# A change to a kernel

A Trainium2 kernel in Tile. Each change is traced through the code before it is run; then its result is given, and at the end why.

## The inputs

The reference program's inputs, by name, type and shape:

~~~text
x: float32 [16, 48, 48, 96]
L0_conv_in_proj_w: float32 [384, 96]
L0_conv_conv_w: float32 [3, 3, 1, 192]
L0_conv_conv_b: float32 [192]
L0_conv_x_proj_w: float32 [4, 38, 192]
L0_conv_dt_proj_w: float32 [4, 192, 6]
L0_conv_dt_proj_b: float32 [4, 192]
L0_conv_A_log: float32 [4, 192, 16]
L0_conv_Ds: float32 [4, 192]
L0_conv_out_proj_w: float32 [96, 192]
L0_conv_e1_w: float32 [384, 192]
L0_conv_e1_b: float32 [384]
L0_conv_bn1_g: float32 [384]
L0_conv_bn1_b: float32 [384]
L0_conv_bn1_m: float32 [384]
L0_conv_bn1_v: float32 [384]
L0_conv_e2_w: float32 [3, 3, 1, 384]
L0_conv_e2_b: float32 [384]
L0_conv_bn2_g: float32 [384]
L0_conv_bn2_b: float32 [384]
L0_conv_bn2_m: float32 [384]
L0_conv_bn2_v: float32 [384]
L0_conv_e3_w: float32 [96, 384]
L0_conv_e3_b: float32 [96]
L0_conv_se1_w: float32 [48, 96]
L0_conv_se1_b: float32 [48]
L0_conv_se2_w: float32 [96, 48]
L0_conv_se2_b: float32 [96]
L0_ffn_W1: float32 [384, 96]
L0_ffn_b1: float32 [384]
L0_ffn_W2: float32 [96, 384]
L0_ffn_b2: float32 [96]
L1_conv_in_proj_w: float32 [384, 96]
L1_conv_conv_w: float32 [192, 1, 3, 3]
L1_conv_conv_b: float32 [192]
L1_conv_x_proj_w: float32 [4, 38, 192]
L1_conv_dt_proj_w: float32 [4, 192, 6]
L1_conv_dt_proj_b: float32 [4, 192]
L1_conv_A_logs: float32 [768, 16]
L1_conv_Ds: float32 [768]
L1_conv_out_norm_g: float32 [192]
L1_conv_out_norm_b: float32 [192]
L1_conv_out_proj_w: float32 [96, 192]
L1_ffn_W1: float32 [384, 96]
L1_ffn_b1: float32 [384]
L1_ffn_W2: float32 [96, 384]
L1_ffn_b2: float32 [96]
~~~

## The kernel

This version passes the check below. Parts that the changes do not touch are left out, as marked.

~~~python
# ... lines 1 to 5 stand in the diff
from concourse import mybir
from concourse._compat import with_exitstack
# ... lines 8 to 14 stand in the diff
AX = mybir.AxisListType
NB = 16
HW = 48
L = HW * HW
DM = 96
DI = 192
NS = 16
DR = 6
NT = L // 128
HID = 384
PW = HW + 2
SUB = 384
CH = 2 * SUB
NCH = L // CH
ND = 32
NG = 4
GROUPS = NS // NG
STEPS = 2 * NCH * 12 * GROUPS
SHARE = (1, 0, 0, 0)
_P = np.arange(128)
KK = np.stack([np.zeros(128, int), (_P >= 64).astype(int), np.ones(128, int)])
DD = np.stack([_P, np.where(_P < 64, 128 + _P, _P), np.where(_P < 64, _P, 64 + _P)])
DB = 128 + _P % 64
class Pack:
    def __init__(self):
        self.at, self.n, self.parts = {}, 0, []
    def add(self, name, a):
        a = np.asarray(a)
        a = a.reshape(a.shape[0], -1)
        self.at[name] = (self.n, a.shape[1], a.shape[0])
        self.n += a.shape[1]
        self.parts.append(a)
    def array(self):
        out = np.zeros((128, self.n), np.float32)
        for (at, width, rows), a in zip(self.at.values(), self.parts):
            out[:rows, at : at + width] = a
        return out
def pack_scan(pk, t, in_proj_w, conv_w, conv_b, x_proj_w, dt_proj_w, dt_proj_b, a_log, ds, out_w):
# ... lines 53 to 55 left out
    pk.add(t + "wza", wt[:, DI : DI + 128])
    pk.add(t + "wzb", wt[:, DI + 128 :])
    pk.add(t + "cw", np.concatenate([conv_w[:128], conv_w[DB]], 1))
    pk.add(t + "cb", np.stack([conv_b[:128], conv_b[DB]], 1))
    wbc = np.zeros((128, 3, 4, NS, 2), np.float32)
    wdt = np.zeros((128, 3, 4, DR), np.float32)
    dtw = np.zeros((4, DR, 2, 3, 128), np.float32)
    vec = np.zeros((128, 2, 3), np.float32)
    dsv = np.zeros((128, 2, 3), np.float32)
    al = np.zeros((ND, NG, 2, 3, 4, GROUPS), np.float32)
    for pair in range(2):
        for j in range(3):
            k = 2 * pair + KK[j]
            rows = x_proj_w[k, :, DD[j]]
            for kk in range(2):
                on = KK[j] == kk
                wdt[on, j, 2 * pair + kk] = rows[on, :DR]
                wbc[on, j, 2 * pair + kk, :, 0] = rows[on, DR : DR + NS]
                wbc[on, j, 2 * pair + kk, :, 1] = rows[on, DR + NS :]
                dtw[2 * pair + kk, :, pair, j, on] = dt_proj_w[k, DD[j]][on]
            vec[:, pair, j] = dt_proj_b[k, DD[j]]
            dsv[:, pair, j] = ds[k, DD[j]]
            rates = a_log[k, DD[j]].reshape(4, ND, GROUPS, NG)
            al[:, :, pair, j] = rates.transpose(1, 3, 0, 2)
    pk.add(t + "wbc", wbc)
    pk.add(t + "wdt", wdt)
    pk.add(t + "dtw", dtw.reshape(4 * DR, -1))
    pk.add(t + "dtb", vec)
    pk.add(t + "ds", dsv)
# ... lines 85 to 89 left out
def folds():
    f = np.zeros((ND, NG, 4, 4, ND), np.float32)
    for i in range(4):
        for d in range(ND):
            f[d, :, i, i, d] = 1.0
    return f.reshape(128, 4 * 128)
def sub(ap):
    return ap.rearrange("p (q f) -> p q f", f=SUB)
def img(ap, w=HW):
    return ap.rearrange("p (h w) -> p h w", w=w)
def swapped(ap):
    return ap.rearrange("p (w h) -> p h w", h=HW)
NQ = L // SUB
PQ = SUB // HW
TQ = SUB // 128
class Net:
    def __init__(self, ctx, tc, wpack, at, b2, ffw):
        self.tc, self.nc = tc, tc.nc
        nc = self.nc
        pool = lambda name, **kw: ctx.enter_context(tc.tile_pool(name=name, **kw))
        self.const = pool("const", bufs=1)
        self.dram = pool("dram", bufs=1, space=bass.MemoryType.DRAM)
        self.small = pool("small", bufs=2)
# ... lines 113 to 120 stand in the diff
        self.w = self.const.tile([128, wpack.shape[1]], F32, name="wpack_sb")
        self.at = at
        half = wpack.shape[1] // 2
        nc.sync.dma_start(self.w[:, :half], wpack[:, :half])
        nc.scalar.dma_start(self.w[:, half:], wpack[:, half:])
        self.ident = self.const.tile([128, 128], F32, name="ident")
        make_identity(nc, self.ident)
        self.ones = self.const.tile([128, 128], F32, name="ones")
        nc.vector.memset(self.ones, 1.0)
        self.eps = {}
        for e in (1e-6, 1e-5):
            self.eps[e] = self.const.tile([128, 1], F32, name=f"eps{len(self.eps)}")
            nc.vector.memset(self.eps[e], e)
        self.a, self.skip = {}, {}
        for t in ("l0", "l1"):
            a = self.const.tile([128, 2 * 12 * GROUPS], F32, name=t + "_a")
            nc.scalar.activation(a, self.get(t + "al"), AF.Exp)
# ... lines 138 to 140 left out
            dv = self.get(t + "ds")
# ... lines 142 to 146 left out
        for t, bias in (("bn1", "e1b"), ("bn2", "e2b")):
            s = self.const.tile([128, 3], F32, name=t + "_s")
            nc.scalar.activation(s, self.get(t + "v"), AF.Sqrt, bias=self.eps[1e-5])
            nc.vector.reciprocal(s, s)
            nc.vector.tensor_tensor(s, s, self.get(t + "g"), ALU.mult)
            b = self.const.tile([128, 3], F32, name=t + "_b")
            nc.vector.tensor_tensor(b, self.get(bias), self.get(t + "m"), ALU.subtract)
            nc.vector.tensor_tensor(b, b, s, ALU.mult)
            nc.vector.tensor_tensor(b, b, self.get(t + "b"), ALU.add)
            self.bn[t] = (s, b)
        self.ow1 = {}
        for v, name in (("g", "ong"), ("b", "onb")):
            for i, half in enumerate("ab"):
                n = (128, 64)[i]
                o = self.const.tile([n, DM], F32, name=f"ow{half}{v}")
                nc.vector.tensor_scalar_mul(o, self.get("l1ow" + half), self.get(name)[:n, i : i + 1])
                self.ow1[v, half] = o
        self.ff = {}
        for i, t in enumerate(("l0", "l1")):
            st = self.bigt([128, HID + 3 * DM], "st")
            nc.sync.dma_start(st, ffw[:, i])
            w8 = self.const.tile([128, HID + 3 * DM], F8, name=t + "_w8")
            nc.vector.tensor_copy(w8, st, saturate=False)
            b8 = self.small.tile([128, 3], F8, name="b8")
            nc.vector.tensor_copy(b8, self.get(t + "b1"), saturate=False)
            b1 = self.const.tile([128, 3], F32, name=t + "_b1")
            nc.vector.tensor_copy(b1, b8)
            b2s = self.small.tile([128, DM], F32, name="b2s")
            nc.scalar.dma_start(b2s, b2[i : i + 1, :].broadcast_to([128, DM]))
            b28 = self.small.tile([128, DM], F8, name="b28")
            nc.vector.tensor_copy(b28, b2s, saturate=False)
            b2q = self.const.tile([128, DM], F16, name=t + "_b2")
            nc.vector.tensor_copy(b2q, b28)
            self.ff[t] = (w8, b1, b2q)
        self.taps = {}
        for name, w, at in (
# ... lines 183 to 189 left out
        ):
            dg = self.one.tile([128, 9, 128], F32, name="dg")
            for k in range(9):
                nc.vector.tensor_scalar_mul(dg[:, k, :], self.ident, self.get(w)[:, at + k : at + k + 1])
            d = self.dram.tile([128, 9 * 128], F32, name="taps_" + name)
            nc.sync.dma_start(d, dg.rearrange("p k m -> p (k m)"))
            self.taps[name] = d
        self.s = []
        for i in range(2):
            d = lambda name, shape: self.dram.tile(shape, F32, name=f"{name}_{i}")
            self.s.append(
                {
                    "x": d("x", [128, NT * DM]),
                    "xt": d("xt", [DM, L]),
                    "u": [d(f"u{j}", [128, L]) for j in range(3)],
                    "y": [d(f"y{j}", [128, L]) for j in range(3)],
                    "bc": d("bc", [4 * NS, NCH * 2 * CH]),
# ... lines 207 to 213 stand in the diff
    def bigt(self, shape, name, dt=F32):
# ... lines 215 to 252 stand in the diff
        p = self.bigt([128, PW * PW], name)
        nc.gpsimd.memset(p[:, : PW + 1], 0.0)
        sides = p[:, PW - 1 : PW - 1 + PW * (PW - 1)].rearrange("p (r w) -> p r w", w=PW)
        nc.gpsimd.memset(sides[:, :, 0:2], 0.0)
        nc.gpsimd.memset(p[:, PW * (PW - 1) :], 0.0)
# ... lines 258 to 268 stand in the diff
                nc.tensor.matmul(
                    img(o[:, :SUB]),
                    lhsT=dg[:, k, :],
                    rhs=img(p, PW)[:, PQ * q + i : PQ * q + i + PQ, j : j + HW],
# ... lines 273 to 315 stand in the diff
                    nc.scalar.activation(
                        swapped(u[2][64:])[:, PQ * q : PQ * q + PQ, :],
                        img(o[64:, :SUB]),
# ... lines 319 to 421 stand in the diff
                        lhsT=self.skip[t][:, j, :] if pair == 0 else self.ident,
                        rhs=first[:, q * SUB : (q + 1) * SUB],
# ... lines 424 to 491 stand in the diff
        s1, b1 = self.bn["bn1"]
# ... lines 493 to 546 stand in the diff
                for k, (y, w) in enumerate(terms):
                    nc.tensor.matmul(
                        o[:, i * DM : (i + 1) * DM],
                        lhsT=y[:, at : at + 128],
                        rhs=w,
# ... lines 552 to 557 stand in the diff
                nc.vector.tensor_tensor(xq, o[:, : TQ * DM], xq, ALU.add)
            else:
                for i in range(TQ):
                    at = TQ * q + i
                    nc.vector.scalar_tensor_tensor(
                        xq[:, i, :],
                        o[:, i * DM : (i + 1) * DM],
                        scale[:, at : at + 1],
                        xq[:, i, :],
# ... lines 567 to 589 stand in the diff
                nc.tensor.matmul(
                    o[:, i : i + 1],
                    lhsT=sq[:, i * 128 : (i + 1) * 128],
                    rhs=self.ones[: sq.shape[0], 0:1],
                    start=(k == 0),
# ... lines 595 to 602 stand in the diff
    def feed_forward(self, t, x):
        nc = self.nc
# ... lines 605 to 656 stand in the diff
        yield from self.before("l1", s, x)
    def final(self, i, out):
        nc, s = self.nc, self.s[i]
        ya, yb = yield from self.merge(s)
# ... lines 661 to 683 stand in the diff
    net = Net(ctx, tc, wpack, at, b2, ffw)
# ... lines 685 to 703 stand in the diff
        ("l0", i["L0_conv_conv_w"].reshape(9, DI).T, "A_log", "Ds"),
        ("l1", i["L1_conv_conv_w"].reshape(DI, 9), "A_logs", "Ds"),
    ):
        g = lambda n: i[f"L{t[1]}_conv_{n}"]
        pack_scan(
            pk,
            t,
            g("in_proj_w"),
            cw,
            g("conv_b"),
            g("x_proj_w"),
            g("dt_proj_w"),
            g("dt_proj_b"),
            g(al).reshape(4, DI, NS),
            g(ds).reshape(4, DI),
            g("out_proj_w"),
        )
        pk.add(t + "b1", cols(i[f"L{t[1]}_ffn_b1"]))
    g = lambda n: i[f"L0_conv_{n}"]
    for t in ("bn1", "bn2"):
        for v in "gbmv":
            pk.add(t + v, cols(g(f"{t}_{v}")))
    pk.add("e1b", cols(g("e1_b")))
    pk.add("e2b", cols(g("e2_b")))
    pk.add("e1a", g("e1_w").T[:128])
    pk.add("e1c", g("e1_w").T[128:])
    pk.add("e2w", g("e2_w").reshape(9, 3, 128).transpose(2, 1, 0))
    pk.add("e3w", g("e3_w").T.reshape(3, 128, DM).transpose(1, 0, 2))
# ... lines 732 to 740 left out
    for k in range(2):
        ffw[:DM, k, :HID] = i[f"L{k}_ffn_W1"].T
        ffw[:, k, HID:] = i[f"L{k}_ffn_W2"].T.reshape(3, 128, DM).transpose(1, 0, 2).reshape(128, 3 * DM)
    b2 = np.stack([i["L0_ffn_b2"], i["L1_ffn_b2"]])
    return pk, ffw, b2
def kernel(**inputs):
    import concourse.bacc as bacc
    from concourse.bass_utils import run_bass_kernel_spmd
    i = {k: np.asarray(v) for k, v in inputs.items()}
    pk, ffw, b2 = packed(i)
    x = np.ascontiguousarray(i["x"]).reshape(NB, L, DM)
    arrays = {
        "in_x_dram": x,
        "in_wpack_dram": pk.array(),
        "in_b2_dram": b2,
        "in_ffw_dram": ffw,
        "in_fold_dram": folds(),
    }
    nc = bacc.Bacc("TRN2", target_bir_lowering=False, num_devices=1)
    ap = {
        n: nc.dram_tensor(n, a.shape, mybir.dt.from_np(a.dtype), kind="ExternalInput").ap()
        for n, a in arrays.items()
    }
    out = nc.dram_tensor("out_0_dram", (NB, L, DM), F32, kind="ExternalOutput").ap()
    with tile.TileContext(nc) as tc:
        metaformer_kernel(
# ... lines 767 to 769 left out
            pk.at,
# ... lines 771 to 776 left out
    return r.results[0]["out_0_dram"].reshape(NB, HW, HW, DM)
~~~

## The check

Each version is built for the chip and then run in the instruction-level simulator with its race detector on. The run must end, and the outputs must be finite and agree with the reference within bounds. A version can fail by a data race, a semaphore race, a deadlock, NaN or inf, wrong values, a read of memory that it has not written, or a refusal by the build. The simulator fills memory that was never written with NaN and refuses most reads of bytes that still belong to an earlier tile. Tile gives a tile its slot at its first write; tiles of one tag take their slots in the order in which the code first writes them, while other ready work may be reordered; a deadlock over slots is found when the kernel is built.

## Change 1, to the kernel above

~~~diff
--- before.py
+++ after.py
@@ -1,5 +1,7 @@
+import collections
+import inspect
+import itertools
 from contextlib import ExitStack
-import ml_dtypes
 import numpy as np
 import concourse.bass as bass
 import concourse.tile as tile
@@ -8,7 +10,6 @@
 from concourse.masks import make_identity
 F32 = mybir.dt.float32
 F16 = mybir.dt.float16
-BF16 = mybir.dt.bfloat16
 F8 = mybir.dt.float8e5
 AF = mybir.ActivationFunctionType
 ALU = mybir.AluOpType
@@ -113,8 +114,7 @@
         self.sw = pool("sw", bufs=2)
         self.ps = pool("ps", bufs=2, space=bass.MemoryType.PSUM)
         self.psy = pool("psy", bufs=1, space=bass.MemoryType.PSUM)
-        self.xp = pool("xp", bufs=1)
-        self.big = pool("big", bufs=5)
+        self.big = pool("big", bufs=6)
         self.one = pool("one", bufs=1)
         self.work = pool("work", bufs=2)
         self.pq = pool("pq", bufs=2, space=bass.MemoryType.PSUM)
@@ -207,7 +207,6 @@
                     "dd": {(p, j): d(f"dd{p}{j}", [128, NCH * 2 * CH]) for p in range(2) for j in range(3)},
                 }
             )
-        self.turn = 0
     def get(self, name):
         at, width, rows = self.at[name]
         return self.w[:rows, at : at + width]
@@ -215,38 +214,81 @@
         return self.big.tile(shape, dt, name=name, tag="big")
     def pst(self, name="pst"):
         return self.pq.tile([128, 512], F32, name=name, tag="pq")
+    def piped(self, n, weight, *stages):
+        vals = [None] * n
+        for t in range(n + len(stages) - 1):
+            for k in reversed(range(len(stages))):
+                q = t - k
+                if 0 <= q < n:
+                    r = stages[k](q, vals[q])
+                    if inspect.isgenerator(r):
+                        r = yield from r
+                    vals[q] = r
+            yield weight if t < n else 1
+    def columns(self, weight, put, *terms):
+        nc = self.nc
+        def product(q, _):
+            o = self.pst()
+            for k, (w, y) in enumerate(terms):
+                nc.tensor.matmul(
+                    o[: w.shape[1], :SUB],
+                    lhsT=w,
+                    rhs=y[:, q * SUB : (q + 1) * SUB],
+                    start=(k == 0),
+                    stop=(k == len(terms) - 1),
+                )
+            return o
+        yield from self.piped(NQ, weight, product, put)
     def norm(self, x, eps):
         nc = self.nc
+        third = NT // 3
+        wide = [128, third, DM]
         m = self.small.tile([128, NT], F32, name="m")
         nc.vector.tensor_reduce(m, x, AX.X, ALU.add)
         nc.vector.tensor_scalar_mul(m, m, 1.0 / DM)
+        yield 3
         xm = self.bigt([128, NT, DM], "xm")
-        nc.gpsimd.tensor_tensor(xm, x, m.unsqueeze(2).broadcast_to([128, NT, DM]), ALU.subtract)
-        yield 6
+        for i in range(3):
+            at = slice(i * third, (i + 1) * third)
+            nc.gpsimd.tensor_tensor(
+                xm[:, at], x[:, at], m[:, at].unsqueeze(2).broadcast_to(wide), ALU.subtract
+            )
+            yield 2
+        yield 3
         sq = self.bigt([128, NT, DM], "sq")
         nc.scalar.activation(sq, xm, AF.Square)
+        yield 4
         s = self.small.tile([128, NT], F32, name="s")
         nc.vector.tensor_reduce(s, sq, AX.X, ALU.add)
-        yield 2
+        yield 3
         nc.scalar.activation(s, s, AF.Sqrt, bias=self.eps[eps], scale=1.0 / DM)
+        yield 5
         r = self.small.tile([128, NT], F32, name="r")
         nc.vector.reciprocal(r, s)
-        nc.gpsimd.tensor_tensor(xm, xm, r.unsqueeze(2).broadcast_to([128, NT, DM]), ALU.mult)
-        yield 4
+        yield 3
+        for i in range(3):
+            at = slice(i * third, (i + 1) * third)
+            nc.gpsimd.tensor_tensor(
+                xm[:, at], xm[:, at], r[:, at].unsqueeze(2).broadcast_to(wide), ALU.mult
+            )
+            yield 2
+        yield 3
         return xm
     def channels_first(self, xn, dt, name):
         nc = self.nc
         xt = self.bigt([DM, L], name, dt)
-        for q in range(NQ):
+        def turned(q, _):
             p = self.pst()
             for i in range(TQ):
                 nc.tensor.transpose(p[:DM, i * 128 : (i + 1) * 128], xn[:, TQ * q + i, :], self.ident)
+            return p
+        def put(q, p):
             out = xt[:, q * SUB : (q + 1) * SUB]
             if dt == F32:
                 nc.scalar.copy(out, p[:DM, :SUB])
             else:
                 nc.vector.tensor_copy(out, p[:DM, :SUB], saturate=False)
-            yield 1
+        yield from self.piped(NQ, 1.5, turned, put)
         return xt
     def padded(self, name):
         nc = self.nc
@@ -258,11 +300,13 @@
         return p
     def inside(self, p, q):
         return img(p, PW)[:, 1 + PQ * q : 1 + PQ + PQ * q, 1 : 1 + HW]
-    def conv(self, p, name, done):
-        nc = self.nc
+    def diagonals(self, name):
         dg = self.one.tile([128, 9, 128], F32, name="dg")
-        nc.sync.dma_start(dg.rearrange("p k m -> p (k m)"), self.taps[name])
-        for q in range(NQ):
+        self.nc.sync.dma_start(dg.rearrange("p k m -> p (k m)"), self.taps[name])
+        return dg
+    def conv(self, p, dg, put):
+        nc = self.nc
+        def nine(q, _):
             o = self.pst()
             for k in range(9):
                 i, j = divmod(k, 3)
@@ -273,43 +317,41 @@
                     start=(k == 0),
                     stop=(k == 8),
                 )
-            yield 6
-            done(q, o)
-            yield 0.8
+                if k in (1, 3, 5):
+                    yield 1.5
+            return o
+        yield from self.piped(NQ, 2, nine, put)
     def before(self, t, s, x):
         nc = self.nc
         xn = yield from self.norm(x, 1e-6)
         xt = yield from self.channels_first(xn, F32, "xt")
-        nc.scalar.dma_start(s["xt"], xt)
+        nc.sync.dma_start(s["xt"], xt)
         u = [None] * 3
         cb = self.get(t + "cb")
         for name, half in (("wxa", "a"), ("wxb", "b")):
+            dg = self.diagonals(t + half)
             p = self.padded(name)
-            for q in range(NQ):
-                o = self.pst()
-                nc.tensor.matmul(
-                    o[:, :SUB], lhsT=self.get(t + name), rhs=xt[:, q * SUB : (q + 1) * SUB], start=True, stop=True
-                )
+            def pixels(q, o):
                 nc.scalar.copy(self.inside(p, q), img(o[:, :SUB]))
-                yield 0.7
+            yield from self.columns(1.5, pixels, (self.get(t + name), xt))
             if half == "a":
                 u[0] = self.bigt([128, L], "u0")
-                def done(q, o):
+                def put(q, o):
                     nc.scalar.activation(
                         u[0][:, q * SUB : (q + 1) * SUB], o[:, :SUB], AF.Identity, bias=cb[:, 0:1]
                     )
-                yield from self.conv(p, t + half, done)
+                yield from self.conv(p, dg, put)
                 nc.scalar.activation(u[0], u[0], AF.Silu)
-                yield 1
+                yield 5
                 u[1] = self.bigt([128, L], "u1")
                 nc.scalar.copy(swapped(u[1][64:]), img(u[0][64:]))
-                yield 1
+                yield 3
                 u[2] = self.bigt([128, L], "u2")
                 nc.scalar.copy(swapped(u[2][:64]), img(u[0][:64]))
-                nc.scalar.dma_start(s["u"][0], u[0])
-                yield 1
+                nc.sync.dma_start(s["u"][0], u[0])
+                yield 3
             else:
-                def done(q, o):
+                def put(q, o):
                     nc.scalar.activation(
                         u[1][:64, q * SUB : (q + 1) * SUB], o[:64, :SUB], AF.Identity, bias=cb[:64, 1:2]
                     )
@@ -319,103 +361,115 @@
                         AF.Identity,
                         bias=cb[64:, 1:2],
                     )
-                yield from self.conv(p, t + half, done)
+                yield from self.conv(p, dg, put)
                 nc.scalar.activation(u[1][:64], u[1][:64], AF.Silu)
                 nc.scalar.activation(u[2][64:], u[2][64:], AF.Silu)
-                yield 1
+                yield 7
                 for j in (1, 2):
-                    nc.scalar.dma_start(s["u"][j], u[j])
+                    nc.sync.dma_start(s["u"][j], u[j])
         wbc = self.get(t + "wbc").rearrange("p (j m) -> p j m", j=3)
         wdt = self.get(t + "wdt").rearrange("p (j m) -> p j m", j=3)
         dts = self.bigt([4 * DR, L], "dts")
-        for c in range(NCH):
-            row = self.work.tile([128, CH], F32, name="row", tag="w3")
-            for q in range(2):
-                cs = slice(c * CH + q * SUB, c * CH + (q + 1) * SUB)
-                for w, m in ((wdt, 4 * DR), (wbc, 128)):
-                    o = self.pst()
-                    for j in range(3):
-                        nc.tensor.matmul(
-                            o[:m, :SUB], lhsT=w[:, j, :], rhs=u[j][:, cs], start=(j == 0), stop=(j == 2)
-                        )
-                    out = dts[:, cs] if m < 128 else row[:, q * SUB : (q + 1) * SUB]
-                    nc.scalar.copy(out, o[:m, :SUB])
-                    yield 2
-            to = s["bc"].rearrange("r (c w f) -> r c w f", c=NCH, w=2)[:, c]
-            nc.scalar.dma_start(to, row)
+        def put(q, o):
+            nc.scalar.copy(dts[:, q * SUB : (q + 1) * SUB], o[: 4 * DR, :SUB])
+        yield from self.columns(2, put, *((wdt[:, j, :], u[j]) for j in range(3)))
+        rows = {}
+        def put(q, o):
+            c, half = divmod(q, 2)
+            if half == 0:
+                rows[c] = self.work.tile([128, CH], F32, name="row", tag="w3")
+            nc.scalar.copy(rows[c][:, half * SUB : (half + 1) * SUB], o[:, :SUB])
+            if half == 1:
+                to = s["bc"].rearrange("r (c w f) -> r c w f", c=NCH, w=2)[:, c]
+                nc.sync.dma_start(to, rows[c])
+        yield from self.columns(2, put, *((wbc[:, j, :], u[j]) for j in range(3)))
         dtw = self.get(t + "dtw").rearrange("p (a m) -> p a m", m=128)
+        def inputs(pair, j, dl):
+            to = s["dd"][pair, j].rearrange("p (c w f) -> p c w f", c=NCH, w=2)
+            nc.sync.dma_start(to[:, :, 0, :], dl.rearrange("p (c f) -> p c f", c=NCH))
+            for c in range(NCH):
+                du = self.work.tile([128, CH], F32, name="du", tag="w3")
+                cs = slice(c * CH, (c + 1) * CH)
+                nc.gpsimd.tensor_tensor(du, dl[:, cs], u[j][:, cs], ALU.mult)
+                nc.sync.dma_start(to[:, c, 1, :], du)
+                yield 2
+        done = None
         for pair in range(2):
             for j in range(3):
                 col = 3 * pair + j
                 dl = self.bigt([128, L], "dl")
-                for q in range(NQ):
-                    o = self.pst()
-                    cs = slice(q * SUB, (q + 1) * SUB)
-                    nc.tensor.matmul(o[:, :SUB], lhsT=dtw[:, col, :], rhs=dts[:, cs], start=True, stop=True)
+                def put(q, o):
                     nc.scalar.activation(
-                        dl[:, cs], o[:, :SUB], AF.Identity, bias=self.get(t + "dtb")[:, col : col + 1]
+                        dl[:, q * SUB : (q + 1) * SUB],
+                        o[:, :SUB],
+                        AF.Identity,
+                        bias=self.get(t + "dtb")[:, col : col + 1],
                     )
-                    yield 0.7
+                yield from self.columns(1.5, put, (dtw[:, col, :], dts))
                 nc.scalar.activation(dl, dl, AF.Softplus)
-                to = s["dd"][pair, j].rearrange("p (c w f) -> p c w f", c=NCH, w=2)
-                nc.scalar.dma_start(to[:, :, 0, :], dl.rearrange("p (c f) -> p c f", c=NCH))
-                yield 1
-                for c in range(NCH):
-                    du = self.work.tile([128, CH], F32, name="du", tag="w3")
-                    cs = slice(c * CH, (c + 1) * CH)
-                    nc.gpsimd.tensor_tensor(du, dl[:, cs], u[j][:, cs], ALU.mult)
-                    nc.sync.dma_start(to[:, c, 1, :], du)
-                    yield 1.9
-    def scan(self, t, s):
-        nc = self.nc
-        rates = self.a[t].rearrange("p (a b i g) -> p a b i g", a=2, b=3, i=4)
+                yield 5
+                if done:
+                    yield from inputs(*done)
+                done = pair, j, dl
+        yield from inputs(*done)
+    def scans(self, phases):
+        nc, tc = self.nc, self.tc
         steps = []
-        for pair in range(2):
-            for c in range(NCH) if pair == 0 else reversed(range(NCH)):
-                for j in range(3):
-                    for i in range(4):
-                        for g in range(GROUPS):
-                            steps.append((pair, c, j, i, g))
-        held = {}
-        def loaded(pair, c, j, i, g):
-            if g == 0:
-                d = self.sw.tile([128, 2, CH], F32, name="d", bufs=4)
-                rows = s["dd"][pair, j][32 * i : 32 * i + 32, c * 2 * CH : (c + 1) * 2 * CH]
-                nc.sync.dma_start(
-                    d.rearrange("p w f -> p (w f)"), rows.unsqueeze(1).broadcast_to([ND, NG, 2 * CH])
-                )
-                held["d"] = d
-            kk = KK[j][32 * i]
-            if (j, i) in ((0, 0), (1, 2)):
-                b = self.sw.tile([128, 2, CH], F32, name="bc", bufs=6)
-                at = (2 * pair + kk) * NS + g * NG
-                rows = s["bc"][at : at + NG, c * 2 * CH : (c + 1) * 2 * CH]
-                nc.sync.dma_start(
-                    b.rearrange("p w f -> p (w f)"), rows.unsqueeze(0).broadcast_to([ND, NG, 2 * CH])
-                )
-                held["bc", g] = b
-            return held["d"], held["bc", g]
-        def begun(pair, c, j, i, g):
-            d, bc = loaded(pair, c, j, i, g)
+        for f, (t, s, _, _) in enumerate(phases):
+            for pair in range(2):
+                for c in range(NCH) if pair == 0 else reversed(range(NCH)):
+                    for j in range(3):
+                        for i in range(4):
+                            for g in range(GROUPS):
+                                steps.append((f, t, s, pair, c, j, i, g))
+        rates = {t: a.rearrange("p (a b i g) -> p a b i g", a=2, b=3, i=4) for t, a in self.a.items()}
+        todo = [work for _, _, work, _ in phases]
+        total = [w for _, _, _, w in phases]
+        given = [0.0] * len(phases)
+        ds, bcs, firsts, cur, pys = {}, {}, {}, {}, {}
+        folds = collections.deque()
+        kept = {"carry": None, "before": None}
+        def ready(f):
+            assert f == 0 or todo[f - 1] is None, "what a scan reads is not written yet"
+        def load_d(tile):
+            f, t, s, pair, c, j, i, g = steps[tile * GROUPS]
+            ready(f)
+            d = self.sw.tile([128, 2, CH], F32, name="d", bufs=4)
+            rows = s["dd"][pair, j][32 * i : 32 * i + 32, c * 2 * CH : (c + 1) * 2 * CH]
+            nc.sync.dma_start(d.rearrange("p w f -> p (w f)"), rows.unsqueeze(1).broadcast_to([ND, NG, 2 * CH]))
+            ds[tile] = d
+        def load_bc(block, g):
+            f, t, s, pair, c, j, i, _ = steps[block * 6 * GROUPS]
+            ready(f)
+            b = self.sw.tile([128, 2, CH], F32, name="bc", bufs=6)
+            at = (2 * pair + KK[j][32 * i]) * NS + g * NG
+            rows = s["bc"][at : at + NG, c * 2 * CH : (c + 1) * 2 * CH]
+            nc.sync.dma_start(b.rearrange("p w f -> p (w f)"), rows.unsqueeze(0).broadcast_to([ND, NG, 2 * CH]))
+            bcs[block, g] = b
+        def load_first(group):
+            f, t, s, pair, c, j, i, g = steps[group * 4 * GROUPS]
+            ready(f)
+            firsts[group] = self.sw.tile([128, CH], F32, name="first", bufs=1)
+            nc.sync.dma_start(firsts[group], s["u" if pair == 0 else "y"][j][:, c * CH : (c + 1) * CH])
+        def of(n):
+            return ds[n // GROUPS], bcs[n // (6 * GROUPS), n % GROUPS]
+        def decays(n):
+            f, t, s, pair, c, j, i, g = steps[n]
             a = self.ps.tile([128, 2, 512], F32, name="a", tag="ps").rearrange("p q f -> p (q f)")[:, :CH]
-            nc.scalar.activation(a, d[:, 0, :], AF.Exp, scale=rates[:, pair, j, i, g : g + 1])
+            nc.scalar.activation(a, of(n)[0][:, 0, :], AF.Exp, scale=rates[t][:, pair, j, i, g : g + 1])
+            cur["a", n] = a
+        def added(n):
+            d, bc = of(n)
             b = self.sw.tile([128, CH], F32, name="b", bufs=4)
             nc.gpsimd.tensor_tensor(b, d[:, 1, :], bc[:, 0, :], ALU.mult)
-            return a, b, bc[:, 1, :]
-        ready = [begun(*steps[0])]
-        before = carry = py = None
-        for n, (pair, c, j, i, g) in enumerate(steps):
-            if n + 1 < len(steps):
-                ready.append(begun(*steps[n + 1]))
-            a, b, cc = ready.pop(0)
-            cs = slice(c * CH, (c + 1) * CH)
-            if (j, i, g) == (0, 0, 0):
-                before = carry if c != (0, NCH - 1)[pair] else None
-                carry = self.sw.tile([128, 12 * GROUPS], F32, name="carry")
+            cur["b", n] = b
+        def folded(n, hc):
+            f, t, s, pair, c, j, i, g = steps[n]
+            group = n // (4 * GROUPS)
             if (i, g) == (0, 0):
                 py = self.psy.tile([128, 2, 512], F32, name="py")
-                first = self.sw.tile([128, CH], F32, name="first", bufs=1)
-                nc.sync.dma_start(first, s["u" if pair == 0 else "y"][j][:, cs])
+                pys[group] = py
+                first = firsts.pop(group)
                 for q in range(2):
                     nc.tensor.matmul(
                         py[:, q, :SUB],
@@ -424,68 +478,117 @@
                         start=True,
                         stop=False,
                     )
-            way = (lambda ap: ap) if pair == 0 else (lambda ap: ap[:, ::-1])
-            last = CH - 1 if pair == 0 else 0
-            at = (4 * j + i) * GROUPS + g
-            start = 0.0 if before is None else before[:, at : at + 1]
-            here = SHARE[self.turn % len(SHARE)] == 0
-            self.turn += 1
-            h = a if here else self.sw.tile([128, CH], F32, name="h")
-            nc.vector.tensor_tensor_scan(way(h), way(a), way(b), start, ALU.mult, ALU.add)
-            hc = self.sw.tile([128, CH], F32, name="hc", bufs=4)
-            (nc.vector if here else nc.gpsimd).tensor_tensor(hc, h, cc, ALU.mult)
-            if c != (NCH - 1, 0)[pair]:
-                nc.scalar.copy(carry[:, at : at + 1], h[:, last : last + 1])
+                if (group + 1) * 4 * GROUPS < len(steps):
+                    load_first(group + 1)
+            py = pys[group]
+            end = (i, g) == (3, GROUPS - 1)
             for q in range(2):
                 nc.tensor.matmul(
                     py[:, q, :SUB],
                     lhsT=self.fold[:, i, :],
                     rhs=hc[:, q * SUB : (q + 1) * SUB],
                     start=False,
-                    stop=((i, g) == (3, GROUPS - 1)),
+                    stop=end,
                 )
-            if (i, g) == (3, GROUPS - 1):
+            if end:
                 yt = self.sw.tile([128, CH], F32, name="yt", bufs=1)
                 nc.scalar.copy(sub(yt), py[:, :, :SUB])
-                nc.scalar.dma_start(s["y"][j][:, cs], yt)
-            yield
+                nc.sync.dma_start(s["y"][j][:, c * CH : (c + 1) * CH], yt)
+        def step(n):
+            f, t, s, pair, c, j, i, g = steps[n]
+            if (j, i, g) == (0, 0, 0):
+                kept["before"] = kept["carry"] if c != (0, NCH - 1)[pair] else None
+                kept["carry"] = self.sw.tile([128, 12 * GROUPS], F32, name="carry")
+            way = (lambda ap: ap) if pair == 0 else (lambda ap: ap[:, ::-1])
+            last = CH - 1 if pair == 0 else 0
+            at = (4 * j + i) * GROUPS + g
+            start = 0.0 if kept["before"] is None else kept["before"][:, at : at + 1]
+            a, b, cc = cur.pop(("a", n)), cur.pop(("b", n)), of(n)[1][:, 1, :]
+            here = SHARE[n % len(SHARE)] == 0
+            h = a if here else self.sw.tile([128, CH], F32, name="h")
+            nc.vector.tensor_tensor_scan(way(h), way(a), way(b), start, ALU.mult, ALU.add)
+            hc = self.sw.tile([128, CH], F32, name="hc", bufs=4)
+            def product():
+                (nc.vector if here else nc.gpsimd).tensor_tensor(hc, h, cc, ALU.mult)
+            if here:
+                product()
+                product = None
+            if c != (NCH - 1, 0)[pair]:
+                nc.scalar.copy(kept["carry"][:, at : at + 1], h[:, last : last + 1])
+            folds.append((n + (1 if here else 2), n, hc))
+            return product
+        blocks, tiles = len(steps) // (6 * GROUPS), len(steps) // GROUPS
+        bc_at = collections.defaultdict(list)
+        for block in range(blocks):
+            for g, slot in enumerate((-16, -16, -3, -2)):
+                bc_at[block * 6 * GROUPS + slot if block else -16].append((block, g))
+        load_first(0)
+        for n in range(-4 * GROUPS, len(steps) + 3):
+            for block, g in bc_at.get(n, ()):
+                load_bc(block, g)
+            if n % GROUPS == 0 and 0 <= n // GROUPS + 3 < tiles:
+                load_d(n // GROUPS + 3)
+            product = step(n) if 0 <= n < len(steps) else None
+            if 0 <= n + 2 < len(steps):
+                decays(n + 2)
+            if 0 <= n + 3 < len(steps):
+                added(n + 3)
+            if product:
+                product()
+            while folds and folds[0][0] <= n:
+                _, m, hc = folds.popleft()
+                folded(m, hc)
+            if 0 <= n < len(steps):
+                f = n // STEPS
+                share = (n % STEPS + 1) / (AHEAD * STEPS)
+                while todo[f] is not None and (given[f] < total[f] * share or share >= 1):
+                    w = next(todo[f], None)
+                    if w is None:
+                        todo[f] = None
+                    else:
+                        given[f] += w
     def merge(self, s):
         nc = self.nc
         y = []
         for j in range(3):
             y.append(self.bigt([128, L], f"y{j}"))
             nc.sync.dma_start(y[j], s["y"][j])
-        nc.gpsimd.tensor_tensor(img(y[0][:64]), img(y[0][:64]), swapped(y[2][:64]), ALU.add)
-        yield 5.5
-        nc.gpsimd.tensor_tensor(img(y[0][64:]), img(y[0][64:]), swapped(y[1][64:]), ALU.add)
-        yield 5.5
         low = self.bigt([64, L], "low")
         nc.scalar.copy(img(low), swapped(y[2][64:]))
-        yield 1
-        nc.gpsimd.tensor_tensor(y[1][:64], y[1][:64], low, ALU.add)
-        yield 5.5
+        yield 4
+        third = HW // 3
+        for into, of in ((img(y[0][:64]), swapped(y[2][:64])), (img(y[0][64:]), swapped(y[1][64:]))):
+            for i in range(3):
+                at = slice(i * third, (i + 1) * third)
+                nc.gpsimd.tensor_tensor(into[:, at], into[:, at], of[:, at], ALU.add)
+                yield 2
+        for c in range(NCH):
+            cs = slice(c * CH, (c + 1) * CH)
+            nc.gpsimd.tensor_tensor(y[1][:64, cs], y[1][:64, cs], low[:, cs], ALU.add)
+            yield 2
+        yield 3
         return y[0], y[1][:64]
     def gate(self, t, s, ya, yb):
         nc = self.nc
         xt = self.bigt([DM, L], "xt")
         nc.sync.dma_start(xt, s["xt"])
+        yield 4
         z = []
         for name, n in (("wza", 128), ("wzb", 64)):
-            z.append(self.bigt([n, L], name))
-            for q in range(NQ):
-                cs = slice(q * SUB, (q + 1) * SUB)
-                o = self.pst()
-                nc.tensor.matmul(o[:n, :SUB], lhsT=self.get(t + name), rhs=xt[:, cs], start=True, stop=True)
-                nc.scalar.copy(z[-1][:, cs], o[:n, :SUB])
-                yield 0.7
+            zi = self.bigt([n, L], name)
+            z.append(zi)
+            def put(q, o):
+                nc.scalar.copy(zi[:, q * SUB : (q + 1) * SUB], o[:n, :SUB])
+            yield from self.columns(1.5, put, (self.get(t + name), xt))
         for zi in z:
             nc.scalar.activation(zi, zi, AF.Silu)
-        yield 1
+        yield 8
         for zi, y in zip(z, (ya, yb)):
             for c in range(NCH):
                 cs = slice(c * CH, (c + 1) * CH)
                 nc.gpsimd.tensor_tensor(y[:, cs], y[:, cs], zi[:, cs], ALU.mult)
-                yield 1.9
+                yield 2
+        yield 3
         return z
     def branch(self, ya, yb):
         nc = self.nc
@@ -493,54 +596,54 @@
         s2, b2 = self.bn["bn2"]
         t2 = self.bigt([DM, L], "t2")
         for m in range(3):
+            dg = self.diagonals(f"e{m}")
             p = self.padded("e1")
-            for q in range(NQ):
-                cs = slice(q * SUB, (q + 1) * SUB)
-                o = self.pst()
-                for i, (name, y) in enumerate((("e1a", ya), ("e1c", yb))):
-                    nc.tensor.matmul(
-                        o[:, :SUB],
-                        lhsT=self.get(name)[:, m * 128 : (m + 1) * 128],
-                        rhs=y[:, cs],
-                        start=(i == 0),
-                        stop=(i == 1),
-                    )
+            def pixels(q, o):
                 nc.scalar.activation(
                     self.inside(p, q), img(o[:, :SUB]), AF.Relu, bias=b1[:, m : m + 1], scale=s1[:, m : m + 1]
                 )
-                yield 1.4
-            def done(q, o):
+            ms = slice(m * 128, (m + 1) * 128)
+            yield from self.columns(2, pixels, (self.get("e1a")[:, ms], ya), (self.get("e1c")[:, ms], yb))
+            full = self.bigt([128, L], "tm")
+            def put(q, o):
+                nc.scalar.activation(
+                    full[:, q * SUB : (q + 1) * SUB],
+                    o[:, :SUB],
+                    AF.Relu,
+                    bias=b2[:, m : m + 1],
+                    scale=s2[:, m : m + 1],
+                )
+            yield from self.conv(p, dg, put)
+            def put(q, o):
                 cs = slice(q * SUB, (q + 1) * SUB)
-                tm = self.work.tile([128, SUB], F32, name="tm", tag="w1")
-                nc.scalar.activation(tm, o[:, :SUB], AF.Relu, bias=b2[:, m : m + 1], scale=s2[:, m : m + 1])
-                o = self.pst()
-                nc.tensor.matmul(
-                    o[:DM, :SUB], lhsT=self.get("e3w")[:, m * DM : (m + 1) * DM], rhs=tm, start=True, stop=True
-                )
                 if m == 0:
                     nc.scalar.activation(t2[:, cs], o[:DM, :SUB], AF.Identity, bias=self.get("e3b"))
                 else:
                     nc.vector.tensor_tensor(t2[:, cs], o[:DM, :SUB], t2[:, cs], ALU.add)
-            yield from self.conv(p, f"e{m}", done)
+            yield from self.columns(1.5, put, (self.get("e3w")[:, m * DM : (m + 1) * DM], full))
         mean = self.small.tile([DM, 1], F32, name="mean")
         nc.vector.tensor_reduce(mean, t2, AX.X, ALU.add)
         nc.vector.tensor_scalar_mul(mean, mean, 1.0 / L)
+        yield 4
         o = self.pst()
         nc.tensor.matmul(o[:48, :1], lhsT=self.get("se1w"), rhs=mean, start=True, stop=True)
+        yield 3
         s48 = self.small.tile([48, 1], F32, name="s48")
         nc.scalar.activation(s48, o[:48, :1], AF.Relu, bias=self.get("se1b"))
-        yield 2.4
+        yield 3
         o = self.pst()
         nc.tensor.matmul(o[:DM, :1], lhsT=self.get("se2w"), rhs=s48, start=True, stop=True)
+        yield 3
         s96 = self.small.tile([DM, 1], F32, name="s96")
         nc.scalar.activation(s96, o[:DM, :1], AF.Sigmoid, bias=self.get("se2b"))
+        yield 4
         dg = self.small.tile([DM, DM], F32, name="dg96")
         nc.vector.tensor_scalar_mul(dg, self.ident[:DM, :DM], s96)
-        yield 1
+        yield 3
         return t2, dg
     def add_out(self, x, terms, scale=None):
         nc = self.nc
-        for q in range(NQ):
+        def product(q, _):
             o = self.pst()
             for i in range(TQ):
                 at = (TQ * q + i) * 128
@@ -552,6 +655,10 @@
                         start=(k == 0),
                         stop=(k == len(terms) - 1),
                     )
+                if i < TQ - 1:
+                    yield len(terms) / 2
+            return o
+        def put(q, o):
             xq = x[:, TQ * q : TQ * (q + 1), :]
             if scale is None:
                 xq = xq.rearrange("p s c -> p (s c)")
@@ -567,23 +674,32 @@
                         ALU.mult,
                         ALU.add,
                     )
-            yield TQ * len(terms) / 2
+        yield from self.piped(NQ, len(terms) / 2, product, put)
     def centred(self, ya, yb):
         nc = self.nc
         both = (ya, yb)
         squares = [self.bigt([y.shape[0], L], "sq") for y in both]
-        for q in range(NQ):
+        def put(q, o):
             cs = slice(q * SUB, (q + 1) * SUB)
+            for y in both:
+                n = y.shape[0]
+                nc.vector.scalar_tensor_tensor(y[:, cs], o[:n, :SUB], -1.0 / DI, y[:, cs], ALU.mult, ALU.add)
+            return cs
+        def square(q, cs):
+            for y, sq in zip(both, squares):
+                nc.scalar.activation(sq[:, cs], y[:, cs], AF.Square)
+        def total(q, _):
             o = self.pst()
             for i, y in enumerate(both):
                 nc.tensor.matmul(
-                    o[:, :SUB], lhsT=self.ones[: y.shape[0], :], rhs=y[:, cs], start=(i == 0), stop=(i == 1)
+                    o[:, :SUB],
+                    lhsT=self.ones[: y.shape[0], :],
+                    rhs=y[:, q * SUB : (q + 1) * SUB],
+                    start=(i == 0),
+                    stop=(i == 1),
                 )
-            for y, sq in zip(both, squares):
-                n = y.shape[0]
-                nc.vector.scalar_tensor_tensor(y[:, cs], o[:n, :SUB], -1.0 / DI, y[:, cs], ALU.mult, ALU.add)
-                nc.scalar.activation(sq[:, cs], y[:, cs], AF.Square)
-            yield 2.4
+            return o
+        yield from self.piped(NQ, 2.5, total, put, square)
         o = self.pst()
         for i in range(NT):
             for k, sq in enumerate(squares):
@@ -595,8 +711,10 @@
                     stop=(k == 1),
                 )
             yield 0.8
+        yield 2
         r = self.small.tile([128, NT], F32, name="rt")
         nc.scalar.activation(r, o[:, :NT], AF.Sqrt, bias=self.eps[1e-5], scale=1.0 / DI)
+        yield 5
         nc.vector.reciprocal(r, r)
         yield 1
         return r
@@ -605,52 +723,69 @@
         w8, b1, b2 = self.ff[t]
         xn = yield from self.norm(x, 1e-5)
         xq = yield from self.channels_first(xn, F8, "xq")
-        for q in range(NQ):
-            h1 = self.work.tile([128, 3, SUB], F16, name="h1", tag="w3")
-            for m in range(3):
-                o = self.pst()
-                nc.tensor.matmul(
-                    o[:, :SUB],
-                    lhsT=w8[:DM, m * 128 : (m + 1) * 128],
-                    rhs=xq[:, q * SUB : (q + 1) * SUB],
-                    start=True,
-                    stop=True,
-                )
-                nc.scalar.copy(h1[:, m, :], o[:, :SUB])
-                yield 0.7
-                nc.vector.tensor_scalar(h1[:, m, :], h1[:, m, :], b1[:, m : m + 1], 0.0, ALU.add, ALU.max)
-            hq = self.work.tile([128, 3, SUB], F8, name="hq", tag="w1")
-            nc.vector.tensor_copy(hq, h1, saturate=False)
-            yield 0.7
+        hq = self.bigt([128, 3, L], "hq", F8)
+        h1 = {}
+        def hidden(n, _):
+            q, m = divmod(n, 3)
+            o = self.pst()
+            nc.tensor.matmul(
+                o[:, :SUB],
+                lhsT=w8[:DM, m * 128 : (m + 1) * 128],
+                rhs=xq[:, q * SUB : (q + 1) * SUB],
+                start=True,
+                stop=True,
+            )
+            return o
+        def rounded(n, o):
+            q, m = divmod(n, 3)
+            if m == 0:
+                h1[q] = self.work.tile([128, 3, SUB], F16, name="h1", tag="w3")
+            nc.scalar.copy(h1[q][:, m, :], o[:, :SUB])
+        def relu(n, _):
+            q, m = divmod(n, 3)
+            h = h1[q][:, m, :]
+            nc.vector.tensor_scalar(h, h, b1[:, m : m + 1], 0.0, ALU.add, ALU.max)
+            if m == 2:
+                nc.vector.tensor_copy(hq[:, :, q * SUB : (q + 1) * SUB], h1[q], saturate=False)
+        yield from self.piped(3 * NQ, 1.5, hidden, rounded, relu)
+        def product(q, _):
             o = self.pst()
             for i in range(TQ):
+                at = (TQ * q + i) * 128
                 for m in range(3):
                     nc.tensor.matmul(
                         o[:, i * DM : (i + 1) * DM],
-                        lhsT=hq[:, m, i * 128 : (i + 1) * 128],
+                        lhsT=hq[:, m, at : at + 128],
                         rhs=w8[:, HID + m * DM : HID + (m + 1) * DM],
                         start=(m == 0),
                         stop=(m == 2),
                     )
+            return o
+        def half(q, o):
             y1 = self.work.tile([128, TQ, DM], F16, name="y1")
             nc.scalar.copy(y1.rearrange("p s c -> p (s c)"), o[:, : TQ * DM])
-            yield 0.5
+            return y1
+        def add(q, y1):
             nc.gpsimd.tensor_tensor(y1, y1, b2.unsqueeze(1).broadcast_to([128, TQ, DM]), ALU.add)
             xs = x[:, TQ * q : TQ * (q + 1), :]
             nc.gpsimd.tensor_tensor(xs, xs, y1, ALU.add)
-            yield 1.5
+        yield from self.piped(NQ, 2, product, half, add)
+        yield 2
     def tokens(self, src):
-        x = self.xp.tile([128, NT, DM], F32, name="xs")
+        x = self.bigt([128, NT, DM], "xs")
         self.nc.sync.dma_start(x, src)
         return x
     def first(self, i, src):
-        yield from self.before("l0", self.s[i], self.tokens(src))
+        x = self.tokens(src)
+        yield 4
+        yield from self.before("l0", self.s[i], x)
     def middle(self, i, src):
         nc, s = self.nc, self.s[i]
         ya, yb = yield from self.merge(s)
         yield from self.gate("l0", s, ya, yb)
         t2, dg = yield from self.branch(ya, yb)
         x = self.tokens(src)
+        yield 4
         yield from self.add_out(x, [(ya, self.get("l0owa")), (yb, self.get("l0owb")), (t2, dg)])
         yield from self.feed_forward("l0", x)
         nc.sync.dma_start(s["x"], x.rearrange("p s c -> p (s c)"))
@@ -661,23 +796,13 @@
         r = yield from self.centred(ya, yb)
         za, zb = yield from self.gate("l1", s, ya, yb)
         x = self.tokens(s["x"].rearrange("p (s c) -> p s c", c=DM))
+        yield 4
         yield from self.add_out(x, [(ya, self.ow1["g", "a"]), (yb, self.ow1["g", "b"])], r)
         yield from self.add_out(x, [(za, self.ow1["b", "a"]), (zb, self.ow1["b", "b"])])
         yield from self.feed_forward("l1", x)
         nc.sync.dma_start(out, x)
-WORK = {"first": 201, "middle": 464, "final": 151}
-AHEAD = 0.94
-def together(scan, others):
-    total = sum(WORK[name] for name, _ in others)
-    def all_others():
-        for _, gen in others:
-            yield from gen
-    other, done = all_others(), 0
-    for n, _ in enumerate(scan):
-        while done < total * (n + 1) / (AHEAD * STEPS):
-            done += next(other, 1e9)
-    for _ in other:
-        pass
+WORK = {"first": 320, "middle": 720, "final": 244}
+AHEAD = 268 / 288
 @with_exitstack
 def metaformer_kernel(ctx: ExitStack, tc: tile.TileContext, x, wpack, at, b2, ffw, fold, out):
     nc = tc.nc
@@ -685,19 +810,24 @@
     net.fold = net.const.tile([128, 4, 128], F32, name="fold_sb")
     nc.scalar.dma_start(net.fold.rearrange("p a b -> p (a b)"), fold)
     image = lambda ap, m: ap[m].rearrange("(s p) c -> p s c", p=128)
-    first = lambda m: ("first", net.first(m % 2, image(x, m)))
-    middle = lambda m: ("middle", net.middle(m % 2, image(x, m)))
-    final = lambda m: ("final", net.final(m % 2, image(out, m)))
-    scan = lambda t, m: net.scan(t, net.s[m % 2])
-    for _ in first(0)[1]:
-        pass
+    first = lambda m: (net.first(m % 2, image(x, m)), WORK["first"])
+    middle = lambda m: (net.middle(m % 2, image(x, m)), WORK["middle"])
+    final = lambda m: (net.final(m % 2, image(out, m)), WORK["final"])
+    phases = []
+    def phase(t, m, *work):
+        gens = [g for g, _ in work]
+        phases.append((t, net.s[m % 2], itertools.chain(*gens), sum(w for _, w in work)))
     for m in range(0, NB, 2):
-        together(scan("l0", m), [final(m - 1), first(m + 1)] if m else [first(m + 1)])
-        together(scan("l0", m + 1), [middle(m)])
-        together(scan("l1", m), [middle(m + 1)])
-        together(scan("l1", m + 1), [final(m), first(m + 2)] if m + 2 < NB else [final(m)])
-    for _ in final(NB - 1)[1]:
-        pass
+        phase("l0", m, *([final(m - 1)] if m else []), first(m + 1))
+        phase("l0", m + 1, middle(m))
+        phase("l1", m, middle(m + 1))
+        phase("l1", m + 1, final(m), *([first(m + 2)] if m + 2 < NB else []))
+    with tc.manual_schedule():
+        for _ in first(0)[0]:
+            pass
+        net.scans(phases)
+        for _ in final(NB - 1)[0]:
+            pass
 def packed(i):
     pk = Pack()
     for t, cw, al, ds in (
~~~

### Trace

1. The diff, in order.
- Imports: `collections`, `inspect`, `itertools` come in; `ml_dtypes` and `BF16` go.
- Pools: `xp` goes; `big` has 6 slots instead of 5.
- `self.turn` goes. New `piped` and `columns`, on tag `pq` (2 one-bank slots).
- `norm` and `merge` split their GpSimd work; `channels_first`, `conv`, `before`, `gate`, `branch`, `add_out`, `centred` and `feed_forward` become staged. Tag `w1` disappears; `tm` and `hq` move to `big`.
- `scan` becomes one `scans` over all phases, with explicit prefetch of `d`, `bc`, `first`, `a`, `b` and delayed folds.
- `tokens` uses `big`. Many DMAs move from scalar to sync.
- `together` becomes a list of phases under `tc.manual_schedule()`.

2. Space. The largest `big` tile is `p`, 50*50*4 = 10000 bytes. The sixth slot adds 10000. Removed are `xs`, 18*96*4 = 6912, and two `w1` slots of 384*4 = 1536, so 3072. Net growth is 16 bytes before padding. `hq` takes 3*2304 = 6912 bytes in `big`, which fits. Some packed columns are left out, so a full total cannot be formed. PSUM stays 2*2 + 2 + 2 = 8 banks. Closed by the small growth.

3. Constants: NCH = 3, GROUPS = 4, STEPS = 2*3*12*4 = 288. If emission order is execution order per engine, a slot deadlock needs a tile whose later access is emitted after the write that needs its slot. Each tag is therefore counted in emission order.

4. `big` in `before`. `x`, `xm`, `sq` make 3. Then `xt`, `p`, `u0`; then `xt`, `u0`, `u1`, `u2`, and the second `p` makes 5. After that come `u0..u2`, `dts`, and `dl`. Does `if done: yield from inputs(*done)` keep too much alive? The second `dl` is written while the first awaits its `inputs`: 3 + 1 + 2 = 6. The third `dl` is first written only after the first one's `inputs` has been emitted, so again 6. It fits exactly, with no other worker: `itertools.chain(*gens)` runs bodies one after another.

5. `big` elsewhere. `merge`: three `y` plus `low`, 4. `gate`: `ya`, `yb`, `xt`, `wza`, `wzb`, 5. `branch`: `ya`, `yb`, `t2`, `p`, `tm`, 5. `centred`: two `y` and two `sq`, 4. `final` before `add_out`: `ya`, `yb`, `za`, `zb`, `xs`, 5. `feed_forward`: `x`, `xq`, `hq` plus at most `xm`, 4. None exceeds 6.

6. `piped`. Stages run in reversed order: at t = 0 product(0); at t = 1 put(0), then product(1); at t = 6 put(5) alone. So a PSUM tile is read before the next product needs a slot, and two `pq` slots suffice. `r = yield from r` recovers the tile from generator stages such as `nine`. In `feed_forward`, at t = 4 relu(2) reads and converts `h1[0]`, then rounded(3) allocates `h1[1]`: two `w3` slots suffice. `add(q-2)` precedes `half(q-1)` for `y1`. Closures over `p`, `dl`, `zi`, `full` are consumed before those names are rebound.

7. Operands of `columns`. `w.shape[1]` is 24 for `wdt`, 128 for `wbc`, 128 or 64 for `wza`/`wzb`, 96 for `e3w`; contraction rows match (96 with `xt`, 24 with `dts`, 128 and 64 with `ya`, `yb`). N = 384 fits one bank of 512 fp32. The puts of `columns` read PSUM only on scalar or vector, consistent with the Trainium skill's PSUM page, which bars GpSimd from PSUM. The `hq` layout `[128, 3, L]` is sliced at `at`, matching its token order.

8. `d`, 4 slots. At n = 4T, `load_d(T+3)`. Live are T (decays 4T+2 and 4T+3 are still to come), T+1, T+2: four with the new one. T-1's last read is decays(4T-1), at n = 4T-3. The first loads are at n = -12, -8, -4, and added(0) comes at n = -3.

9. `bc`, 6 slots. For block b, g 0 and 1 load at 24b-16: 4 + 2 = 6. At 24b-3, g 2 needs the slot of (b-1, 0), whose last product is step 24b-4, already emitted. That step has n % 4 = 0, so its GpSimd product is delayed; yet `if product: product()` runs in the same trip. At 24b-2, g 3 takes the slot of (b-1, 1), last read at 24b-3. First uses are at 24b-3, -2, -1 and 24b, never before the load: g 0 and 1 loaded earlier, g 2 at 24b-3 for use at 24b-1, g 3 at 24b-2 for use at 24b.

10. `a` (2 slots) and the rest. At n, `step(n)` emits scan, in-place product and carry copy, and only then `decays(n+2)`. Only a(n+1) is live besides. When n % 4 = 0, `h` is an SBUF tile, so the GpSimd product touches no PSUM. `b` has at most 3 live. `hc`: n = 0 is due at 2, n = 1 at 2, and hc(2) is written before both folds: 3 of 4. `carry` needs the previous and the current, 2.

11. Is `py` with one slot safe? `folds` is first-in first-out, so all of one group's folds and its `yt` copy precede the next group's first matmul. `first` is reloaded after the matmuls reading it. For pair 1, group 9 reads the `y[0]` chunk 2 written by group 6; its load is emitted at group 8's first fold. Group 11 reads what group 8 wrote, loaded at group 10.

12. Phase boundaries. AHEAD*STEPS is 268, so background work is exhausted at n % 288 = 267, or 268 under float rounding. The next phase's earliest load is `bc` at 272; `first` for group 18 follows the fold of step 272; `d` for tile 72 is at 276. The `ready` assertion holds.

13. Does `merge` read `y` too early? `middle(0)` starts at n = 288. Step 287 has 287 % 4 = 3, so its fold is due at 288, and the fold loop stands above the `while todo[f]` loop. The last `yt` DMA is thus emitted before the read. For the last phase the range reaches len+2, and the fold due at len is emitted before `final(15)`. The DMA skill page gives no queue-only ordering between DMAs, so the wait must come from Tile's tracking of the `dram` tiles.

14. Parity of `s`. In phase l0 m the scan uses `s[m%2]` while `final(m-1)` and then `first(m+1)` use the other. In l0 m+1, `middle(m)` writes `s[m%2]` only after that scan's loads have been emitted. No overlap across the pair.

15. Splits. `norm` covers 3*6 = 18 rows; `merge` covers 3*16 = 48 rows and 3*768 columns. `low` is copied from `y[2][64:]`, which nothing overwrites. The GpSimd chain in `norm` stays on the same partitions. One `dg` slot: `diagonals` for the next conv follows the previous conv's matmuls.

16. Removed names: no printed line still uses `BF16`, `ml_dtypes`, `xp` or `turn`; the left-out lines cannot be inspected. The body of `tc.manual_schedule()` is likewise not shown.

17. Weighing. No fault was found. The riskiest places are the exactly filled `big` tag with two `dl` tiles, closed by `if done: yield from inputs(*done)` before the third, and the `bc` reload at 24b-3, closed by `if product: product()` in the trip before. The remaining risk is the unseen manual scheduling. The forecast is a pass.

Verdict before the run: it passes the check (chance of passing: 84 in 100).

### Result

The version passed the check. It also gave the right result on a Trainium2 chip.

## Why change 1 passed

A near version failed with a data race:

~~~text
PsumBankConflict: PSUM bank conflict (core 0): Activation READ(a_803) and the earlier DVE READ(a_803) both use PSUM bank 3, partitions 0-31, and nothing orders them: the earlier instruction is DVE instruction #107 and engine Activation is only synchronized with DVE instructions through #106.
Prior Instruction I-824 : DVE TensorTensor wait:S[DVE_49]>=106 out=[dt.float32@hc_823_set:[[768, 128], [1, 768]]] in=[dt.float32@a_803_set:[[1024, 128], [1, 768]], dt.float32@bc_785_set+768:[[1536, 128], [1, 768]]] op=AluOpType.mult  update:S[DVE_49]++1
[cut]
~~~

From that version to this one:

~~~diff
--- before.py
+++ after.py
@@ -508,15 +508,12 @@
             h = a if here else self.sw.tile([128, CH], F32, name="h")
             nc.vector.tensor_tensor_scan(way(h), way(a), way(b), start, ALU.mult, ALU.add)
-            carried = None
-            if c != (NCH - 1, 0)[pair]:
-                carried = nc.scalar.copy(kept["carry"][:, at : at + 1], h[:, last : last + 1])
             hc = self.sw.tile([128, CH], F32, name="hc", bufs=4)
             def product():
-                return (nc.vector if here else nc.gpsimd).tensor_tensor(hc, h, cc, ALU.mult)
+                (nc.vector if here else nc.gpsimd).tensor_tensor(hc, h, cc, ALU.mult)
             if here:
-                p = product()
-                if carried is not None:
-                    tc.declare_no_dep(p.ins, carried.ins, reason="both read h")
+                product()
                 product = None
+            if c != (NCH - 1, 0)[pair]:
+                nc.scalar.copy(kept["carry"][:, at : at + 1], h[:, last : last + 1])
             folds.append((n + (1 if here else 2), n, hc))
             return product
~~~

The change could most easily have broken in `step`. When `here` is true, `h` is `a`, a PSUM tile, so `(nc.vector if here else nc.gpsimd).tensor_tensor(hc, h, cc, ALU.mult)` on VectorE and `nc.scalar.copy(kept["carry"][:, at : at + 1], h[:, last : last + 1])` on ScalarE read the same bank. Neither writes it, so no data flows between them, yet they must not overlap. The PSUM page of the Trainium skill counts two different engines reading one bank × quadrant as a collision, reads against reads included.

This version calls `product()` and then the copy with no exemption, so the builder's ordering of the pair stays in force. The near version differs by `tc.declare_no_dep(p.ins, carried.ins, reason="both read h")`, and by emitting the copy first. Its run names just this: an Activation READ and a DVE READ of `a_803` in bank 3, partitions 0-31, with Activation synchronized only through DVE #106 while the reader is #107. I-824 is that product: a TensorTensor mult from `a_803` into `hc_823`. The Activation instruction itself is cut; the carry copy is the only printed ScalarE read of an `a` tile. The deciding rule comes from the skill page and the message. That the exemption is what removed the wait is read from the diff.

The trace in hindsight. The forecast was right. Steps 4 and 8 to 13 decided it: the slot counts, the prefetch distances and the phase boundaries close when recounted. The gap is in step 10: it lists "scan, in-place product and carry copy" but asks only about slots and whether the GpSimd product touches PSUM, never whether the VectorE product and the ScalarE copy may read one bank of `a` together. Step 7 tests which engines may reach PSUM, not collisions. Step 2's total and step 16 rest on left-out lines, and the body of `tc.manual_schedule()` is not shown; the pass settles those doubts for the simulator, and the separate chip run gave the right result.

To carry over. When a change makes two engines read one bank × quadrant of a PSUM tile, treat the two reads as a pair that must be ordered, and check that nothing such as `declare_no_dep` with "both read h" lifts that order.
